# A change to a kernel

A Trainium2 kernel in raw Bass. Each change is traced through the code before it is run; then its result is given, and at the end why.

## The inputs

The reference program's inputs, by name, type and shape:

~~~text
L0_attn_x: float32 [1, 2048, 128]
L0_attn_W1: float32 [128, 512]
L0_attn_b1: float32 [512]
L0_attn_W2: float32 [128, 128]
L0_attn_b2: float32 [128]
L0_attn_gamma: float32 [128]
L0_attn_beta: float32 [128]
L0_ffn_w_gate: float32 [352, 128]
L0_ffn_w_up: float32 [352, 128]
L0_ffn_w_down: float32 [128, 352]
~~~

## The kernel

This version passes the check below.

~~~python
from contextlib import ExitStack
import concourse.bass as bass
from concourse import mybir
F32 = mybir.dt.float32
BF16 = mybir.dt.bfloat16
U32 = mybir.dt.uint32
ALU = mybir.AluOpType
ACT = mybir.ActivationFunctionType
AX_X = mybir.AxisListType.X
P = 128
EPS = 1e-5
BLOCK = 16
FP4_MAX = 6.0
SCALE_MIN = 1e-12
JUST_BELOW = 1.0 - 2.0 ** -22
EXPONENT = 0x7F800000
Q_TERMS = (0, 0, 1, 1, 0, 2)
K_TERMS = (0, 1, 0, 1, 2, 0)
WIDTHS = (512, 512, 512, 256, 256)
class Count:
    def __init__(self):
        self.n = 0
    def next(self):
        self.n += 1
        return self.n
def build(nc, x, W1, b1, W2, b2, gamma, beta, w_gate, w_up, w_down, out):
    _, S, D = x.shape
    FF = w_gate.shape[0]
    HD = 8
    CH = 512
    NCH = S // CH
    KT = S // P
    TPC = CH // P
    SLOTS = 8
    M = 4
    FEAT = 3
    PARTS = 5
    TERMS = len(Q_TERMS)
    RING = 3
    SB = 3
    LAG = 2
    WARM_UP = 8
    KEEP_WARM = {"y": 5, "xqT": 33, "gate": 2, "hqT": 28, "down": 2}
    FT = [(0, P), (P, P), (2 * P, FF - 2 * P)]
    NBF = FF // BLOCK
    NBD = D // BLOCK
    assert D == P and len(FT) == 3 and sum(WIDTHS) == S
    x_v = x[0].rearrange("(t p) d -> p t d", p=P)
    out_v = out[0].rearrange("(t p) d -> p t d", p=P)
    Q0 = [sum(WIDTHS[:c]) for c in range(len(WIDTHS))]
    STEPS = [(c, g, i) for c, w in enumerate(WIDTHS) for g in range(M * w // CH) for i in range(KT)]
    BEGIN = [STEPS.index((c, 0, 0)) for c in range(len(WIDTHS))] + [len(STEPS)]
    M_ORDER = (0, 2, 1, 3)
    def ms(c, g):
        per = CH // WIDTHS[c]
        return M_ORDER[g * per:(g + 1) * per]
    AV = [6 + c % 2 for c in range(len(WIDTHS))]
    def spare_bank(at):
        return 13 - AV[STEPS[at - LAG][0]] if at >= LAG else 7
    PREP_AT = {0: ("k", 3), 1: ("v", 1), 3: ("v", 2), 5: ("v", 3), 8: ("u", 0), 10: ("q", 1), 12: ("u", 1),
               14: ("q", 2), 16: ("u", 2), 18: ("q", 3), 20: ("u", 3), 25: ("w2", 0), 29: ("gate", 0),
               33: ("up", 0), 38: ("down", 0)}
    PAIR_BASE = [67, 97, 131, 161, 195, 213, 231]
    PAIR_JOBS = {0: ("y", 0), 5: ("xqT", 0), 6: ("gate", 0), 7: ("gate", 1), 8: ("up", 0), 9: ("up", 1),
                 14: ("hqT", 0), 15: ("hqT", 1), 16: ("down", 0)}
    JOB_AT = {at: (kind, i, None) for at, (kind, i) in PREP_AT.items()}
    for p, base in enumerate(PAIR_BASE):
        JOB_AT |= {base + d: (kind, i, p) for d, (kind, i) in PAIR_JOBS.items()}
    JOBS = [JOB_AT[at] for at in sorted(JOB_AT)]
    JOB_BANK = [spare_bank(at) for at in sorted(JOB_AT)]
    job_no = {job: k for k, job in enumerate(JOBS)}
    ACT_JOBS = [k for k, (kind, i, p) in enumerate(JOBS)
                if kind in ("k", "q", "v", "u") or (kind == "gate" and p is not None)]
    VEC_JOBS = [k for k in range(len(JOBS)) if k not in ACT_JOBS]
    LAST = len(PAIR_BASE)
    assert 2 * (LAST + 1) == KT
    def pair_chunk(p):
        return max(c for c in range(len(WIDTHS)) if Q0[c] <= 2 * p * P)
    with ExitStack() as ctx:
        def sb(name, shape, dt=F32):
            return ctx.enter_context(nc.sbuf_tensor(name, shape, dt))
        def sem(name):
            return ctx.enter_context(nc.semaphore(name))
        ps = ctx.enter_context(nc.psum_tensor("ps", [P, 8, CH], F32))
        ident = sb("ident", [P, P])
        mean_mat = sb("mean_mat", [P, P])
        ones_row = sb("ones_row", [1, P])
        minus_half = sb("minus_half", [P, 1])
        eps_col = sb("eps_col", [P, 1])
        zeros = sb("zeros", [P, CH], BF16)
        table_probe = sb("table_probe", [P, 1])
        x_sb = sb("x_sb", [P, KT, D])
        w1_sb = sb("w1_sb", [D, 4 * D])
        w1_qk = sb("w1_qk", [D, 2, D])
        b1_col = sb("b1_col", [P, 3])
        BV = 3 * 32
        b1v_rows = sb("b1v_rows", [BV, D])
        b1v_resid = sb("b1v_resid", [BV, D])
        b1v_parts = sb("b1v_parts", [BV, 3, D], BF16)
        ones_bf16 = sb("ones_bf16", [BV, P], BF16)
        w2_sb = sb("w2_sb", [D, D])
        b2_row = sb("b2_row", [1, D])
        gamma_col = sb("gamma_col", [P, 1])
        beta_col = sb("beta_col", [P, 1])
        beta_mat = sb("beta_mat", [P, P])
        w2_gamma = sb("w2_gamma", [D, D])
        w2_centred = sb("w2_centred", [D, D])
        y_bias = sb("y_bias", [P, D])
        wgate_n = sb("wgate_n", [P, 3, D])
        wup_n = sb("wup_n", [P, 3, D])
        wdown_n = sb("wdown_n", [P, FF])
        wgate_t = sb("wgate_t", [D, FF])
        wup_t = sb("wup_t", [D, FF])
        wdown_t = sb("wdown_t", [P, 3, D])
        xT = sb("xT", [D, S])
        feat = sb("feat", [P, FEAT, CH])
        parts = sb("parts", [P, PARTS, 3, CH], BF16)
        uT = sb("uT", [P, S])
        v_sb = sb("v_sb", [P, 2, TPC * D])
        v_pad = sb("v_pad", [P, KT, M, D])
        k_stack = sb("k_stack", [P, SLOTS, S], BF16)
        q_stack = sb("q_stack", [P, SLOTS, S], BF16)
        attn = sb("attn", [P, RING, 2, 2, CH])
        zu = sb("zu", [P, CH])
        class Rows:
            def __init__(self, buffers):
                (self.stats, self.mv, self.ve, self.rstd, self.amax, self.scale, self.rscale, self.x1p,
                 self.x1, self.xn, self.magic, self.gate, self.hqT, self.x2) = buffers
        shapes = {"stats": [P, 6], "mv": [P, 3, 2], "ve": [P, 1], "rstd": [P, 3], "amax": [P, NBF],
                  "scale": [P, NBF], "rscale": [P, NBF], "x1p": [P, D], "x1": [P, D],
                  "xn": [P, FF], "magic": [P, FF], "gate": [P, FF], "hqT": [P, 3, P], "x2": [P, D]}
        ROWS = [Rows([sb(f"{name}_{k}", shape) for name, shape in shapes.items()]) for k in "ab"]
        xqT = sb("xqT", [D, 2, P])
        TAIL_SMALL, TAIL_GATE, TAIL_UP = (6, 7), (0, 4), (1, 5)
        x_loaded = [sem(f"x_loaded{c}") for c in range(NCH)]
        zeros_ready, ident_ready, consts_ready = sem("zeros_ready"), sem("ident_ready"), sem("consts_ready")
        b1k_loaded, b1_loaded = sem("b1k_loaded"), sem("b1_loaded")
        b1v_loaded, b1v_ready = sem("b1v_loaded"), sem("b1v_ready")
        w1_loaded, w_loaded, w1_qk_ready = sem("w1_loaded"), sem("w_loaded"), sem("w1_qk_ready")
        head_mm, head_act = sem("head_mm"), sem("head_act")
        split_done = sem("split_done")
        stack_zeroed, stack_zeroed_early = sem("stack_zeroed"), sem("stack_zeroed_early")
        v_zeroed, v_zeroed_early, v_padded = sem("v_zeroed"), sem("v_zeroed_early"), sem("v_padded")
        stacked = [[sem(f"stacked{n}_{go}") for go in range(3 if n < 5 else 1)] for n in range(2 * NCH)]
        scores_ready, attn_ready = sem("scores_ready"), sem("attn_ready")
        av_done, av_taken = sem("av_done"), sem("av_taken")
        job_made, job_by_act, job_by_vec = sem("job_made"), sem("job_by_act"), sem("job_by_vec")
        w2_ready, wq_ready = sem("w2_ready"), sem("wq_ready")
        vec_order, pool_order = sem("vec_order"), sem("pool_order")
        var_ready, rstd_ready = sem("var_ready"), sem("rstd_ready")
        xq_ready, hq_ready = sem("xq_ready"), sem("hq_ready")
        tail_y, tail_xqT, tail_xqT_copied = sem("tail_y"), sem("tail_xqT"), sem("tail_xqT_copied")
        tail_gate, tail_silu, tail_up = sem("tail_gate"), sem("tail_silu"), sem("tail_up")
        tail_hqT, tail_hqT_copied, tail_down = sem("tail_hqT"), sem("tail_hqT_copied"), sem("tail_down")
        x2_ready, out_written = sem("x2_ready"), [sem(f"out_written{k}") for k in "ab"]
        HEAD = [("xT", 0, 0), ("xT", 1, 1), ("k", 0, 2), ("q", 0, 3), ("xT", 2, 4), ("k", 1, 5), ("xT", 3, 7),
                ("v", 0, 6), ("k", 2, 7)]
        head_last = {job[2]: n for n, job in enumerate(HEAD)}
        head_no = {job[:2]: n for n, job in enumerate(HEAD)}
        SPLITS = [("k", 0), ("q", 0), ("k", 1), ("k", 2), ("k", 3), ("q", 1), ("q", 2), ("q", 3)]
        split_no = {job: n for n, job in enumerate(SPLITS)}
        W_LOADS = 9
        block = ctx.enter_context(nc.Block())
        GOES = (slice(0, None, 4), slice(2, None, 4), slice(1, None, 2))
        def stack(eng, n, go):
            kind, c = SPLITS[n]
            to, terms = (k_stack, K_TERMS) if kind == "k" else (q_stack, Q_TERMS)
            for part in range(3):
                eng.wait_ge(split_done, 3 * n + part + 1)
                for t in (t for t in range(TERMS) if terms[t] == part):
                    eng.dma_start(to[t::8, GOES[go], c * CH:(c + 1) * CH],
                                  parts[GOES[go], n % PARTS, part, :]).then_inc(stacked[n][go], 16)
        def stack_all(eng, n):
            kind, c = SPLITS[n]
            to, terms = (k_stack, K_TERMS) if kind == "k" else (q_stack, Q_TERMS)
            for part in range(3):
                eng.wait_ge(split_done, 3 * n + part + 1)
                for t in (t for t in range(TERMS) if terms[t] == part):
                    eng.dma_start(to[t::8, :, c * CH:(c + 1) * CH],
                                  parts[:, n % PARTS, part, :]).then_inc(stacked[n][0], 16)
        def wait_stack(eng, n, go=0):
            eng.wait_ge(stacked[n][go], 16 * TERMS)
        @block.sync
        def _(sp):
            sp.dma_start(x_sb[:, 0:TPC, :], x_v[:, 0:TPC, :]).then_inc(x_loaded[0], 16)
            sp.dma_start(w1_sb[:, :], W1).then_inc(w1_loaded, 16)
            for c in range(1, NCH):
                tiles = slice(c * TPC, (c + 1) * TPC)
                sp.dma_start(x_sb[:, tiles, :], x_v[:, tiles, :]).then_inc(x_loaded[c], 16)
            sp.wait_ge(zeros_ready, 2)
            for part in range(3):
                sp.dma_start(b1v_rows[32 * part:32 * part + 1, :],
                             b1[D:2 * D].rearrange("(a n) -> a n", a=1)).then_inc(b1v_loaded, 16)
            sp.wait_ge(stack_zeroed_early, 1)
            stack(sp, split_no[("k", 0)], 0)
            sp.wait_ge(stack_zeroed, 1)
            for c in range(1, NCH):
                stack(sp, split_no[("k", c)], 0)
            sp.wait_ge(stack_zeroed, 2)
            for go in (1, 2):
                for c in range(NCH):
                    stack(sp, split_no[("k", c)], go)
            sp.wait_ge(stack_zeroed, 3)
            for c in range(1, NCH):
                stack_all(sp, split_no[("q", c)])
            for n in range(KT):
                sp.wait_ge(x2_ready, n + 1)
                sp.dma_start(out_v[:, n, :], ROWS[n % 2].x2[:, :]).then_inc(out_written[n % 2], 16)
            for k in range(2):
                sp.wait_ge(out_written[k], 16 * (KT // 2))
        @block.gpsimd
        def _(pool):
            order = Count()
            def link(ins):
                ins.then_inc(pool_order, 1)
                pool.wait_ge(pool_order, order.next())
            link(pool.memset(ident[:, :], 0.0))
            pool.affine_select(out=ident[:, :], in_=ident[:, :], compare_op=ALU.not_equal, fill=1.0,
                               base=0, pattern=[[-1, P]], channel_multiplier=1).then_inc(ident_ready, 1)
            with nc.allow_non_contiguous_dma(reason="biases onto partitions"):
                for i in (2, 1):
                    col = b1[(i + 1) * D:(i + 2) * D].rearrange("(h s d a) -> h d s a", h=2, d=HD, a=1)
                    for half in range(2):
                        pool.dma_start(b1_col[half * 64:half * 64 + 64, i:i + 1], col[half]).then_inc(
                            b1k_loaded if i == 2 else b1_loaded, 16)
                pool.dma_start(b1_col[:, 0:1], b1[0:D].rearrange("(p a) -> p a", a=1)).then_inc(b1_loaded, 16)
            k_slots = k_stack[:, :, :].rearrange("p (a m) n -> p a m n", m=M)
            q_slots = q_stack[:, :, :].rearrange("p (a m) n -> p a m n", m=M)
            def zero(to):
                return pool.memset(to, 0.0)
            for a in range(2):
                done = zero(k_slots[:, a, 0, CH:S])
            done.then_inc(stack_zeroed, 1)
            pool.memset(ones_row[:, :], 1.0)
            pool.memset(mean_mat[:, :], 1.0 / D)
            pool.memset(minus_half[:, :], -0.5)
            pool.memset(eps_col[:, :], EPS)
            pool.memset(beta_mat[:, :], 1.0).then_inc(consts_ready, 1)
            pool.wait_ge(stack_zeroed_early, 2)
            stack(pool, split_no[("q", 0)], 0)
            def pad_v(c):
                if c == 0:
                    pool.wait_ge(v_zeroed_early, 1)
                    pool.wait_ge(head_act, head_no[("v", 0)] + 1)
                else:
                    pool.wait_ge(v_zeroed, c)
                    pool.wait_ge(job_by_act, ACT_JOBS.index(job_no[("v", c, None)]) + 1)
                for m in range(M):
                    src = v_sb[:, c % 2, :].rearrange("p (t j n) -> p t j n", t=TPC, j=4)
                    to = v_pad[:, c * TPC:(c + 1) * TPC, m, :].rearrange("p t (j n) -> p t j n", j=4)
                    cols = slice(m * HD, (m + 1) * HD)
                    last = pool.tensor_copy(to[:, :, :, cols], src[:, :, :, cols])
                last.then_inc(v_padded, 1)
            pad_v(0)
            zero(v_pad[:, TPC:2 * TPC, :, :]).then_inc(v_zeroed, 1)
            pad_v(1)
            zero(v_pad[:, 2 * TPC:3 * TPC, :, :]).then_inc(v_zeroed, 1)
            pad_v(2)
            zero(v_pad[:, 3 * TPC:4 * TPC, :, :]).then_inc(v_zeroed, 1)
            pad_v(3)
            for a in range(2):
                for m in range(1, M):
                    zero(q_slots[:, a, m, 0:CH])
                    done = zero(k_slots[:, a, m, :])
            done.then_inc(stack_zeroed, 1)
            pool.wait_ge(stack_zeroed, 2)
            for go in (1, 2):
                stack(pool, split_no[("q", 0)], go)
            for s in range(SLOTS):
                done = zero(q_stack[:, s, CH:S])
            done.then_inc(stack_zeroed, 1)
            loads = [(w2_sb[:, :], W2), (gamma_col[:, :], gamma.rearrange("(p a) -> p a", a=1)),
                     (beta_col[:, :], beta.rearrange("(p a) -> p a", a=1)),
                     (b2_row[:, :], b2.rearrange("(a n) -> a n", a=1))]
            for to, w in ((wgate_n, w_gate), (wup_n, w_up)):
                loads += [(to[:, 0:2, :], w[0:2 * P, :].rearrange("(t p) d -> p t d", p=P)),
                          (to[0:FT[2][1], 2, :], w[2 * P:FF, :])]
            loads.append((wdown_n[:, :], w_down))
            assert len(loads) == W_LOADS
            with nc.allow_non_contiguous_dma(reason="gamma and beta onto partitions"):
                for to, frm in loads:
                    pool.dma_start(to, frm).then_inc(w_loaded, 16)
            var_no = Count()
            for p in range(LAST + 1):
                for which in range(3):
                    for r in ROWS:
                        pool.wait_ge(var_ready, var_no.next())
                        link(pool.tensor_tensor(r.ve[:, :], r.mv[:, which, 1:2], eps_col[:, :], ALU.add))
                        pool.tensor_tensor(r.rstd[:, which:which + 1], r.ve[:, :], minus_half[:, :],
                                           ALU.pow).then_inc(rstd_ready, 1)
        @block.tensor
        def _(pe):
            def mm(to, lhsT, rhs, start=True, stop=True):
                return pe.matmul(to, lhsT, rhs, start=start, stop=stop, skip_group_check=True)
            def project(bank, kind, c):
                w = {"u": w1_sb[:, 0:D], "q": w1_qk[:, 0, :], "k": w1_qk[:, 1, :]}[kind]
                return mm(ps[:, bank, :], w, xT[:, c * CH:(c + 1) * CH])
            def project_v(bank, c):
                for i in range(TPC):
                    to = ps[:, bank, i * P:(i + 1) * P]
                    t = (c * TPC + i) * P
                    mm(to, xT[:, t:t + P], w1_sb[:, D:2 * D], start=(i == 0), stop=False)
                return mm(ps[:, bank, :], ones_bf16[:, :],
                          b1v_parts[:, 0:1, :].broadcast_to([BV, TPC, D]), start=False)
            pe.wait_ge(zeros_ready, 1)
            for _ in range(WARM_UP):
                mm(ps[:, 7, :], zeros[:, 0:P], zeros[:, :])
            pe.wait_ge(ident_ready, 1)
            before = {}
            for n, (kind, c, bank) in enumerate(HEAD):
                if bank in before:
                    pe.wait_ge(head_act, before[bank] + 1)
                before[bank] = n
                if kind == "xT":
                    pe.wait_ge(x_loaded[c], 16)
                    for i in range(TPC):
                        last = pe.transpose(ps[:, bank, i * P:(i + 1) * P], x_sb[:, c * TPC + i, :], ident[:, :])
                else:
                    pe.wait_ge(head_act, head_no[("xT", c)] + 1)
                    if (kind, c) == ("k", 0):
                        pe.wait_ge(w1_qk_ready, 1)
                    if kind == "v":
                        pe.wait_ge(b1v_ready, 1)
                        last = project_v(bank, c)
                    else:
                        last = project(bank, kind, c)
                last.then_inc(head_mm, 1)
            def wait_stacked(c, g, i):
                n_k, n_q = split_no[("k", i // TPC)], split_no[("q", Q0[c] // CH)]
                if c == 0 and g < 3:
                    if i % TPC == 0:
                        wait_stack(pe, n_k, g)
                    if i == 0:
                        wait_stack(pe, n_q, g)
                elif c and g == i == 0 and Q0[c] % CH == 0:
                    wait_stack(pe, n_q)
            def scores(at):
                c, g, i = STEPS[at]
                w = WIDTHS[c]
                wait_stacked(c, g, i)
                for a in range(2):
                    n = 2 * at + a
                    bank = 2 * (n % SB)
                    if n >= SB:
                        pe.wait_ge(attn_ready, n - SB + 1)
                    else:
                        pe.wait_ge(head_act, max(head_last[bank], head_last[bank + 1]) + 1)
                    for k, m in enumerate(ms(c, g)):
                        for half in range(2):
                            rows = slice(64 * half, 64 * half + 64)
                            last = mm(ps[:, bank + half, k * w:(k + 1) * w],
                                      k_stack[rows, M * a + m, i * P:(i + 1) * P],
                                      q_stack[rows, M * a + m, Q0[c]:Q0[c] + w])
                    last.then_inc(scores_ready, 1)
            def times_v(at):
                c, g, i = STEPS[at]
                w = WIDTHS[c]
                pe.wait_ge(attn_ready, 2 * (at + 1))
                if c == g == 0 and i % TPC == 0:
                    pe.wait_ge(v_padded, i // TPC + 1)
                if g == i == 0:
                    wait_spare(AV[c], at + LAG)
                for k, m in enumerate(ms(c, g)):
                    for a in range(2):
                        for half in range(2):
                            cols = slice(32 * (2 * half + a), 32 * (2 * half + a) + 32)
                            last = mm(ps[cols, AV[c], 0:w], v_pad[:, i, m, cols],
                                      attn[:, at % RING, a, half, k * w:(k + 1) * w],
                                      start=(m == M_ORDER[0] and i == 0), stop=(m == M_ORDER[-1] and i == KT - 1))
                last.then_inc(av_done, 1)
            def wait_job(k):
                if k in ACT_JOBS:
                    pe.wait_ge(job_by_act, ACT_JOBS.index(k) + 1)
                else:
                    pe.wait_ge(job_by_vec, VEC_JOBS.index(k) + 1)
            def wait_spare(bank, at):
                ks = [k for k, (a, b) in enumerate(zip(sorted(JOB_AT), JOB_BANK)) if b == bank and a < at]
                if ks:
                    wait_job(ks[-1])
                else:
                    pe.wait_ge(head_act, head_last[bank] + 1)
            def job(at):
                kind, i, p = JOB_AT[at]
                k = job_no[(kind, i, p)]
                bank = JOB_BANK[k]
                if k:
                    wait_job(k - 1)
                else:
                    pe.wait_ge(head_act, head_last[bank] + 1)
                if at >= BEGIN[1] + LAG:
                    pe.wait_ge(av_taken, STEPS[at - LAG][0])
                if p is not None:
                    last = behind(kind, i, p, bank)
                elif kind in ("u", "q", "k"):
                    last = project(bank, kind, i)
                elif kind == "v":
                    last = project_v(bank, i)
                elif kind == "w2":
                    pe.wait_ge(consts_ready, 1)
                    pe.wait_ge(w2_ready, 1)
                    mm(ps[:, bank, 0:D], mean_mat[:, :], w2_gamma[:, :])
                    mm(ps[:, bank, D:2 * D], beta_mat[:, :], w2_sb[:, :], stop=False)
                    last = mm(ps[:, bank, D:2 * D], ones_row[:, :], b2_row[:, :], start=False)
                elif kind == "down":
                    pe.wait_ge(wq_ready, 3)
                    for t, (f0, fn) in enumerate(FT):
                        last = pe.transpose(ps[0:fn, bank, t * P:(t + 1) * P], wdown_n[:, f0:f0 + fn], ident[:, :])
                else:
                    pe.wait_ge(wq_ready, 1 if kind == "gate" else 2)
                    src = wgate_n if kind == "gate" else wup_n
                    for t, (f0, fn) in enumerate(FT):
                        last = pe.transpose(ps[:, bank, f0:f0 + fn], src[0:fn, t, :], ident[0:fn, 0:fn])
                last.then_inc(job_made, 1)
            def y_of(tile, small, off):
                c = pair_chunk(tile // 2)
                z = zu[:, tile * P - Q0[c]:(tile + 1) * P - Q0[c]]
                pe.transpose(ps[:, small, off:off + P], z, ident[:, :])
                return mm(ps[:, small, off + P:off + 2 * P], z, w2_centred[:, :])
            def hqT_of(r, bank):
                for t, (f0, fn) in enumerate(FT):
                    last = pe.transpose(ps[0:fn, bank, t * P:(t + 1) * P], r.xn[:, f0:f0 + fn], ident[:, :])
                return last
            def down_of(r, small, off):
                for t, (f0, fn) in enumerate(FT):
                    last = mm(ps[:, small, off:off + D], r.hqT[0:fn, t, :], wdown_t[0:fn, t, :],
                              start=(t == 0), stop=(t == 2))
                return last
            def behind(kind, i, p, bank):
                if kind == "y":
                    y_of(2 * p, bank, 0)
                    return y_of(2 * p + 1, bank, 2 * P)
                if kind == "xqT":
                    pe.wait_ge(xq_ready, 2 * p + 2)
                    pe.transpose(ps[:, bank, 0:P], ROWS[0].xn[:, 0:D], ident[:, :])
                    return pe.transpose(ps[:, bank, P:2 * P], ROWS[1].xn[:, 0:D], ident[:, :])
                if kind == "gate":
                    return mm(ps[:, bank, 0:FF], xqT[:, i, :], wgate_t[:, :])
                if kind == "up":
                    return mm(ps[:, bank, 0:FF], xqT[:, i, :], wup_t[:, :])
                if kind == "hqT":
                    pe.wait_ge(hq_ready, 2 * p + i + 1)
                    return hqT_of(ROWS[i], bank)
                down_of(ROWS[0], bank, 0)
                return down_of(ROWS[1], bank, P)
            for at in range(len(STEPS)):
                scores(at)
                if at >= LAG:
                    times_v(at - LAG)
                if at in JOB_AT:
                    job(at)
            for at in range(len(STEPS) - LAG, len(STEPS)):
                times_v(at)
            def keep_warm(piece):
                for _ in range(KEEP_WARM.get(piece, 0)):
                    mm(ps[:, 2, :], zeros[:, 0:P], zeros[:, :])
            keep_warm("y")
            pe.wait_ge(av_taken, len(WIDTHS))
            for i in range(2):
                y_of(2 * LAST + i, TAIL_SMALL[i], 0).then_inc(tail_y, 1)
            keep_warm("xqT")
            for i, r in enumerate(ROWS):
                pe.wait_ge(xq_ready, 2 * LAST + i + 1)
                pe.transpose(ps[:, TAIL_SMALL[i], 0:P], r.xn[:, 0:D], ident[:, :]).then_inc(tail_xqT, 1)
            keep_warm("gate")
            for i in range(2):
                pe.wait_ge(tail_xqT_copied, i + 1)
                mm(ps[:, TAIL_GATE[i], 0:FF], xqT[:, i, :], wgate_t[:, :]).then_inc(tail_gate, 1)
            for i in range(2):
                mm(ps[:, TAIL_UP[i], 0:FF], xqT[:, i, :], wup_t[:, :]).then_inc(tail_up, 1)
            keep_warm("hqT")
            for i, r in enumerate(ROWS):
                pe.wait_ge(hq_ready, 2 * LAST + i + 1)
                hqT_of(r, TAIL_GATE[i]).then_inc(tail_hqT, 1)
            keep_warm("down")
            for i, r in enumerate(ROWS):
                pe.wait_ge(tail_hqT_copied, i + 1)
                down_of(r, TAIL_SMALL[i], 0).then_inc(tail_down, 1)
        @block.scalar
        def _(act):
            def silu(to, frm, **kw):
                return act.activation(to, frm, ACT.Silu, **kw)
            act.wait_ge(zeros_ready, 1)
            silu(table_probe[:, :], zeros[:, 0:1])
            def project(kind, c, bank):
                if kind == "v":
                    if c >= 2:
                        act.wait_ge(v_padded, c - 1)
                    return silu(v_sb[:, c % 2, :], ps[:, bank, :])
                if kind == "u":
                    return silu(uT[:, c * CH:(c + 1) * CH], ps[:, bank, :], bias=b1_col[:, 0:1])
                n = split_no[(kind, c)]
                if n >= FEAT:
                    act.wait_ge(split_done, 3 * (n - FEAT + 1))
                return silu(feat[:, n % FEAT, :], ps[:, bank, :],
                            bias=b1_col[:, 1:2] if kind == "q" else b1_col[:, 2:3])
            for n, (kind, c, bank) in enumerate(HEAD):
                act.wait_ge(head_mm, n + 1)
                if kind == "xT":
                    last = act.activation(xT[:, c * CH:(c + 1) * CH], ps[:, bank, :], ACT.Copy)
                else:
                    if (kind, c) == ("k", 0):
                        act.wait_ge(b1k_loaded, 32)
                    elif (kind, c) == ("q", 0):
                        act.wait_ge(b1_loaded, 48)
                    last = project(kind, c, bank)
                last.then_inc(head_act, 1)
            def job(at):
                kind, i, p = JOB_AT[at]
                k = job_no[(kind, i, p)]
                if k not in ACT_JOBS:
                    return
                act.wait_ge(job_made, k + 1)
                if p is None:
                    project(kind, i, JOB_BANK[k]).then_inc(job_by_act, 1)
                else:
                    silu(ROWS[i].gate[:, :], ps[:, JOB_BANK[k], 0:FF]).then_inc(job_by_act, 1)
            for at in range(len(STEPS)):
                for a in range(2):
                    n = 2 * at + a
                    act.wait_ge(scores_ready, n + 1)
                    if a == 0 and at >= RING:
                        act.wait_ge(av_done, at - RING + 1)
                    b = 2 * (n % SB)
                    silu(attn[:, at % RING, a, :, :], ps[:, b:b + 2, :]).then_inc(attn_ready, 1)
                    if a == 0 and at - 1 in JOB_AT:
                        job(at - 1)
            for i in range(2):
                act.wait_ge(tail_xqT, i + 1)
                act.activation(xqT[:, i, :], ps[:, TAIL_SMALL[i], 0:P], ACT.Copy).then_inc(tail_xqT_copied, 1)
            for i, r in enumerate(ROWS):
                act.wait_ge(tail_gate, i + 1)
                silu(r.gate[:, :], ps[:, TAIL_GATE[i], 0:FF]).then_inc(tail_silu, 1)
            for i, r in enumerate(ROWS):
                act.wait_ge(tail_hqT, i + 1)
                fn = FT[2][1]
                act.activation(r.hqT[:, 0:2, :].rearrange("p t n -> p (t n)"), ps[:, TAIL_GATE[i], 0:2 * P], ACT.Copy)
                act.activation(r.hqT[0:fn, 2, :], ps[0:fn, TAIL_GATE[i], 2 * P:3 * P], ACT.Copy).then_inc(
                    tail_hqT_copied, 1)
        @block.vector
        def _(dve):
            order = Count()
            rstd_no = Count()
            def link(ins):
                ins.then_inc(vec_order, 1)
                dve.wait_ge(vec_order, order.next())
            def wait_made(kind, i, p):
                k = job_no[(kind, i, p)]
                dve.wait_ge(job_made, k + 1)
                return JOB_BANK[k]
            def wait_taken(kind, i, p):
                dve.wait_ge(job_by_vec, VEC_JOBS.index(job_no[(kind, i, p)]) + 1)
            def split(kind, c):
                n = split_no[(kind, c)]
                if (kind, c) in head_no:
                    dve.wait_ge(head_act, head_no[(kind, c)] + 1)
                else:
                    dve.wait_ge(job_by_act, ACT_JOBS.index(job_no[(kind, c, None)]) + 1)
                if n >= PARTS:
                    for go in range(3):
                        wait_stack(dve, n - PARTS, go)
                f, p = feat[:, n % FEAT, :], parts[:, n % PARTS, :, :]
                dve.tensor_copy(p[:, 0, :], f).then_inc(split_done, 1)
                dve.wait_ge(split_done, 3 * n + 1)
                link(dve.tensor_tensor(f, f, p[:, 0, :], ALU.subtract))
                dve.tensor_copy(p[:, 1, :], f).then_inc(split_done, 1)
                dve.wait_ge(split_done, 3 * n + 2)
                dve.tensor_tensor(p[:, 2, :], f, p[:, 1, :], ALU.subtract).then_inc(split_done, 1)
            class Blocks:
                def __init__(self, src, dst, nparts, nb, r):
                    def wide(t):
                        return t.unsqueeze(2).broadcast_to([nparts, nb, BLOCK])
                    self.src, self.dst = src, dst
                    self.amax, self.scale = r.amax[0:nparts, 0:nb], r.scale[0:nparts, 0:nb]
                    self.rscale = r.rscale[0:nparts, 0:nb]
                    self.wide_scale, self.wide_rscale = wide(self.scale), wide(self.rscale)
                    self.xn, self.magic = r.xn[0:nparts, 0:nb * BLOCK], r.magic[0:nparts, 0:nb * BLOCK]
                    self.xn_blocks = self.xn.rearrange("p (b k) -> p b k", k=BLOCK)
                    self.step_before = None
            def fp4(tensors, done=None):
                def each(op):
                    for t in tensors:
                        if t.step_before is not None:
                            dve.wait_ge(vec_order, t.step_before)
                        op(t).then_inc(vec_order, 1)
                        t.step_before = order.next()
                each(lambda t: dve.tensor_reduce(t.amax, t.src, AX_X, ALU.max, apply_absolute_value=True))
                each(lambda t: dve.tensor_scalar(t.scale, t.amax, 1.0 / FP4_MAX, SCALE_MIN, ALU.mult, ALU.max))
                each(lambda t: dve.reciprocal(t.rscale, t.scale))
                each(lambda t: dve.scalar_tensor_tensor(out=t.xn_blocks, in0=t.src, scalar=JUST_BELOW,
                                                        in1=t.wide_rscale, op0=ALU.mult, op1=ALU.mult))
                each(lambda t: dve.tensor_scalar(t.magic.bitcast(U32), t.xn.bitcast(U32), EXPONENT, None,
                                                 ALU.bitwise_and))
                each(lambda t: dve.tensor_scalar(t.magic, t.magic, 1.0, 1.5 * 2.0 ** 22, ALU.max, ALU.mult))
                each(lambda t: dve.tensor_tensor(t.xn, t.xn, t.magic, ALU.add))
                each(lambda t: dve.tensor_tensor(t.xn, t.xn, t.magic, ALU.subtract))
                for t in tensors:
                    dve.wait_ge(vec_order, t.step_before)
                    last = dve.tensor_tensor(t.dst, t.xn_blocks, t.wide_scale, ALU.mult)
                    if done is not None:
                        last.then_inc(done, 1)
                return last
            def take_av(c):
                w = WIDTHS[c]
                dve.wait_ge(av_done, BEGIN[c + 1])
                for p in range(LAST):
                    if pair_chunk(p) == c - 1:
                        dve.wait_ge(job_made, job_no[("y", 0, p)] + 1)
                dve.scalar_tensor_tensor(out=zu[:, 0:w], in0=ps[:, AV[c], 0:w], scalar=1.0 / S,
                                         in1=uT[:, Q0[c]:Q0[c] + w], op0=ALU.mult, op1=ALU.mult).then_inc(av_taken, 1)
            def statistics(src, which, r):
                dve.bn_stats(r.stats[:, :], src)
                dve.drain()
                dve.bn_aggr(r.mv[:, which, :], r.stats[:, :]).then_inc(var_ready, 1)
            def normalise(src, to, which, r):
                return dve.tensor_scalar(to, src, r.mv[:, which, 0:1], r.rstd[:, which:which + 1],
                                         ALU.subtract, ALU.mult)
            def y_plus_x(r, y, tile):
                dve.wait_ge(rstd_ready, rstd_no.next())
                return dve.scalar_tensor_tensor(out=r.x1p[:, :], in0=y, scalar=r.rstd[:, 0:1],
                                                in1=x_sb[:, tile, :], op0=ALU.mult, op1=ALU.add)
            def quantised_x():
                tensors = []
                for r in ROWS:
                    dve.wait_ge(rstd_ready, rstd_no.next())
                    link(normalise(r.x1p[:, :], r.x1[:, :], 1, r))
                    tensors.append(Blocks(r.x1[:, :].rearrange("p (b k) -> p b k", k=BLOCK),
                                          r.xn[:, 0:D].rearrange("p (b k) -> p b k", k=BLOCK), P, NBD, r))
                fp4(tensors, xq_ready)
            def quantised_h():
                fp4([Blocks(r.gate[:, :].rearrange("p (b k) -> p b k", k=BLOCK),
                            r.xn[:, :].rearrange("p (b k) -> p b k", k=BLOCK), P, NBF, r) for r in ROWS], hq_ready)
            def finish(p):
                for i, r in enumerate(ROWS):
                    dve.wait_ge(rstd_ready, rstd_no.next())
                    if p:
                        dve.wait_ge(out_written[i], 16 * p)
                    normalise(r.x1p[:, :], r.x2[:, :], 2, r).then_inc(x2_ready, 1)
            def to_quantised_x(p):
                bank = wait_made("y", 0, p)
                for i, r in enumerate(ROWS):
                    statistics(ps[:, bank, 2 * i * P:(2 * i + 1) * P], 0, r)
                link(y_plus_x(ROWS[0], ps[:, bank, P:2 * P], 2 * p))
                y_plus_x(ROWS[1], ps[:, bank, 3 * P:4 * P], 2 * p + 1).then_inc(job_by_vec, 1)
                statistics(ROWS[0].x1p[:, :], 1, ROWS[0])
                wait_taken("y", 0, p)
                statistics(ROWS[1].x1p[:, :], 1, ROWS[1])
                quantised_x()
            def copy_xqT(p):
                bank = wait_made("xqT", 0, p)
                dve.tensor_copy(xqT[:, :, :].rearrange("d i n -> d (i n)"), ps[:, bank, 0:2 * P]).then_inc(job_by_vec, 1)
            def to_quantised_h(p):
                for i, r in enumerate(ROWS):
                    bank = wait_made("up", i, p)
                    dve.wait_ge(job_by_act, ACT_JOBS.index(job_no[("gate", i, p)]) + 1)
                    dve.tensor_tensor(r.gate[:, :], r.gate[:, :], ps[:, bank, 0:FF], ALU.mult).then_inc(job_by_vec, 1)
                wait_taken("up", 1, p)
                quantised_h()
            def copy_hqT(p):
                fn = FT[2][1]
                for i, r in enumerate(ROWS):
                    bank = wait_made("hqT", i, p)
                    dve.tensor_copy(r.hqT[:, 0:2, :].rearrange("p t n -> p (t n)"), ps[:, bank, 0:2 * P])
                    dve.tensor_copy(r.hqT[0:fn, 2, :], ps[0:fn, bank, 2 * P:3 * P]).then_inc(job_by_vec, 1)
            def to_out(p):
                bank = wait_made("down", 0, p)
                link(dve.tensor_tensor(ROWS[0].x1p[:, :], ps[:, bank, 0:D], ROWS[0].x1[:, :], ALU.add))
                dve.tensor_tensor(ROWS[1].x1p[:, :], ps[:, bank, D:2 * D], ROWS[1].x1[:, :],
                                  ALU.add).then_inc(job_by_vec, 1)
                statistics(ROWS[0].x1p[:, :], 2, ROWS[0])
                wait_taken("down", 0, p)
                statistics(ROWS[1].x1p[:, :], 2, ROWS[1])
                finish(p)
            k_slots = k_stack[:, :, :].rearrange("p (a m) n -> p a m n", m=M)
            q_slots = q_stack[:, :, :].rearrange("p (a m) n -> p a m n", m=M)
            dve.memset(zeros[:, :], 0.0).then_inc(zeros_ready, 1)
            dve.memset(b1v_rows[:, :], 0.0).then_inc(zeros_ready, 1)
            dve.memset(ones_bf16[:, :], 1.0)
            dve.memset(k_slots[:, 0, 0, 0:CH], 0.0)
            dve.memset(k_slots[:, 1, 0, 0:CH], 0.0).then_inc(stack_zeroed_early, 1)
            dve.memset(q_slots[:, 0, 0, 0:CH], 0.0)
            dve.memset(q_slots[:, 1, 0, 0:CH], 0.0).then_inc(stack_zeroed_early, 1)
            dve.memset(v_pad[:, 0:TPC, :, :], 0.0).then_inc(v_zeroed_early, 1)
            dve.wait_ge(w1_loaded, 16)
            for i in (1, 0):
                src = w1_sb[:, (2 + i) * D:(3 + i) * D].rearrange("k (h s d) -> k h d s", h=2, d=HD)
                for half in range(2):
                    to = w1_qk[:, i, half * 64:half * 64 + 64].rearrange("k (d s) -> k d s", d=HD)
                    last = dve.tensor_copy(to, src[:, half, :, :])
            last.then_inc(w1_qk_ready, 1)
            dve.wait_ge(b1v_loaded, 3 * 16)
            link(dve.tensor_copy(b1v_parts[:, 0, :], b1v_rows[:, :]))
            link(dve.tensor_tensor(b1v_resid[:, :], b1v_rows[:, :], b1v_parts[:, 0, :], ALU.subtract))
            link(dve.tensor_copy(b1v_parts[:, 1, :], b1v_resid[:, :]))
            link(dve.tensor_tensor(b1v_parts[:, 2, :], b1v_resid[:, :], b1v_parts[:, 1, :], ALU.subtract))
            dve.tensor_copy(b1v_parts[32:33, 0, :], b1v_parts[32:33, 1, :])
            dve.tensor_copy(b1v_parts[64:65, 0, :], b1v_parts[64:65, 2, :]).then_inc(b1v_ready, 1)
            for job in SPLITS[0:5]:
                split(*job)
            dve.wait_ge(w_loaded, 16 * W_LOADS)
            dve.wait_ge(consts_ready, 1)
            dve.tensor_scalar(w2_gamma[:, :], w2_sb[:, :], gamma_col[:, 0:1], None, ALU.mult)
            dve.tensor_scalar(beta_mat[:, :], beta_mat[:, :], beta_col[:, 0:1], None, ALU.mult).then_inc(w2_ready, 1)
            def quantise_rows(w):
                blocks = w[:, 0:2, :].rearrange("p t (b k) -> p (t b) k", k=BLOCK)
                link(fp4([Blocks(blocks, blocks, P, 2 * NBD, ROWS[0])]))
                fn = FT[2][1]
                blocks = w[0:fn, 2, :].rearrange("p (b k) -> p b k", k=BLOCK)
                fp4([Blocks(blocks, blocks, fn, NBD, ROWS[0])], wq_ready)
            quantise_rows(wgate_n)
            split("q", 1)
            quantise_rows(wup_n)
            split("q", 2)
            split("q", 3)
            blocks = wdown_n[:, :].rearrange("p (b k) -> p b k", k=BLOCK)
            fp4([Blocks(blocks, blocks, P, NBF, ROWS[0])], wq_ready)
            bank = wait_made("w2", 0, None)
            dve.tensor_tensor(w2_centred[:, :], w2_gamma[:, :], ps[:, bank, 0:D], ALU.subtract)
            dve.tensor_copy(y_bias[:, :], ps[:, bank, D:2 * D]).then_inc(job_by_vec, 1)
            wait_taken("w2", 0, None)
            dve.tensor_tensor(x_sb[:, :, :], x_sb[:, :, :], y_bias[:, :].unsqueeze(1).broadcast_to([P, KT, D]),
                              ALU.add)
            bank = wait_made("gate", 0, None)
            dve.tensor_copy(wgate_t[:, :], ps[:, bank, 0:FF]).then_inc(job_by_vec, 1)
            bank = wait_made("up", 0, None)
            dve.tensor_copy(wup_t[:, :], ps[:, bank, 0:FF]).then_inc(job_by_vec, 1)
            bank = wait_made("down", 0, None)
            dve.tensor_copy(wdown_t[:, 0:2, :].rearrange("p t n -> p (t n)"), ps[:, bank, 0:2 * P])
            fn = FT[2][1]
            dve.tensor_copy(wdown_t[0:fn, 2, :], ps[0:fn, bank, 2 * P:3 * P]).then_inc(job_by_vec, 1)
            for at in range(BEGIN[1], len(STEPS)):
                if at - LAG in BEGIN:
                    take_av(BEGIN.index(at - LAG) - 1)
                for p, base in enumerate(PAIR_BASE):
                    if at == base:
                        to_quantised_x(p)
                    elif at == base + 5:
                        copy_xqT(p)
                    elif at == base + 9:
                        to_quantised_h(p)
                    elif at == base + 15:
                        copy_hqT(p)
                    elif at == base + 16:
                        to_out(p)
            take_av(len(WIDTHS) - 1)
            for i, r in enumerate(ROWS):
                dve.wait_ge(tail_y, i + 1)
                statistics(ps[:, TAIL_SMALL[i], 0:P], 0, r)
            for i, r in enumerate(ROWS):
                link(y_plus_x(r, ps[:, TAIL_SMALL[i], P:2 * P], 2 * LAST + i))
                statistics(r.x1p[:, :], 1, r)
            quantised_x()
            for i, r in enumerate(ROWS):
                dve.wait_ge(tail_silu, i + 1)
                dve.wait_ge(tail_up, i + 1)
                link(dve.tensor_tensor(r.gate[:, :], r.gate[:, :], ps[:, TAIL_UP[i], 0:FF], ALU.mult))
            quantised_h()
            for i, r in enumerate(ROWS):
                dve.wait_ge(tail_down, i + 1)
                link(dve.tensor_tensor(r.x1p[:, :], ps[:, TAIL_SMALL[i], 0:D], r.x1[:, :], ALU.add))
                statistics(r.x1p[:, :], 2, r)
            finish(LAST)
_INS = ["L0_attn_x", "L0_attn_W1", "L0_attn_b1", "L0_attn_W2", "L0_attn_b2", "L0_attn_gamma", "L0_attn_beta",
        "L0_ffn_w_gate", "L0_ffn_w_up", "L0_ffn_w_down"]
def kernel(**inputs):
    import numpy as np
    import concourse.bacc as bacc
    from concourse.bass_utils import run_bass_kernel_spmd
    nc = bacc.Bacc("TRN2", target_bir_lowering=False, num_devices=1)
    arrays, args = {}, []
    for name in _INS:
        a = np.ascontiguousarray(inputs[name])
        arrays[f"in_{name}"] = a
        args.append(nc.dram_tensor(f"in_{name}", a.shape, mybir.dt.from_np(a.dtype), kind="ExternalInput").ap())
    shape = inputs["L0_attn_x"].shape
    out = nc.dram_tensor("out", shape, F32, kind="ExternalOutput").ap()
    build(nc, *args, out)
    r = run_bass_kernel_spmd(nc, [arrays], core_ids=[0])
    return r.results[0]["out"]
~~~

## The check

Each version is built for the chip and then run in the instruction-level simulator with its race detector on. The run must end, and the outputs must be finite and agree with the reference within bounds. A version can fail by a data race, a semaphore race, a deadlock, NaN or inf, wrong values, a read of memory that it has not written, or a refusal by the build. The simulator fills memory that was never written with NaN and refuses most reads of bytes that still belong to an earlier tile.

## Change 1, to the kernel above

~~~diff
--- before.py
+++ after.py
@@ -16,7 +16,7 @@
 EXPONENT = 0x7F800000
 Q_TERMS = (0, 0, 1, 1, 0, 2)
 K_TERMS = (0, 1, 0, 1, 2, 0)
-WIDTHS = (512, 512, 512, 256, 256)
+WIDTHS = (256,) * 8
 class Count:
     def __init__(self):
         self.n = 0
@@ -58,9 +58,9 @@
     def spare_bank(at):
         return 13 - AV[STEPS[at - LAG][0]] if at >= LAG else 7
     PREP_AT = {0: ("k", 3), 1: ("v", 1), 3: ("v", 2), 5: ("v", 3), 8: ("u", 0), 10: ("q", 1), 12: ("u", 1),
-               14: ("q", 2), 16: ("u", 2), 18: ("q", 3), 20: ("u", 3), 25: ("w2", 0), 29: ("gate", 0),
-               33: ("up", 0), 38: ("down", 0)}
-    PAIR_BASE = [67, 97, 131, 161, 195, 213, 231]
+               14: ("q", 2), 16: ("u", 2), 18: ("q", 3), 20: ("u", 3), 25: ("w2", 0), 28: ("gate", 0),
+               30: ("up", 0), 38: ("down", 0)}
+    PAIR_BASE = [45, 68, 100, 132, 164, 196, 228]
     PAIR_JOBS = {0: ("y", 0), 5: ("xqT", 0), 6: ("gate", 0), 7: ("gate", 1), 8: ("up", 0), 9: ("up", 1),
                  14: ("hqT", 0), 15: ("hqT", 1), 16: ("down", 0)}
     JOB_AT = {at: (kind, i, None) for at, (kind, i) in PREP_AT.items()}
~~~

### Trace

1. The diff, in order.
 - `WIDTHS = (256,) * 8`: eight query chunks. It touches STEPS, BEGIN, Q0, `ms`, AV (banks 6/7), the stack waits, zu and the av_taken counts.
 - PREP_AT: gate moves 29 to 28 and up moves 33 to 30; down stays at 38.
 - PAIR_BASE becomes 45, 68, 100, 132, 164, 196, 228: the job steps and their banks.

2. Shapes. KT = 16 and M*w/CH = 2 groups, so a chunk takes 32 steps. There are 8*32 = 256 steps, as before (3*64 + 2*32). BEGIN = 0, 32, 64, ..., 256. The sum of widths is 2048, so the assert holds. Scores banks still fill: two heads of 256 columns per 512.

3. Heads per group. `per = CH // WIDTHS[c]` = 2, so group 0 holds m = (0, 2) and group 1 holds m = (1, 3). At width 512 chunk 0 took one head per group: 0, 2, 1, 3.

4. Do the stack waits still cover those heads? `GOES = (slice(0, None, 4), slice(2, None, 4), slice(1, None, 2))` fills slots 0,4, then 2,6, then 1,3,5,7. In chunk 0, `wait_stack(pe, n_k, g)` and `wait_stack(pe, n_q, g)` wait for go = g. Group 0 waits for go 0 only, yet reads `k_stack[rows, M * a + m, ...]` with m = 2, slots 2 and 6, which go 1 fills. Group 1 waits for go 1 but reads slots 1,3,5,7, which go 2 fills; g = 2 no longer occurs in chunk 0.

5. Could another wait order slots 2 and 6 before step 0? DVE's early memsets cover only `k_slots[:, 0, 0, ...]`, `k_slots[:, 1, 0, ...]` and the same for q: m = 0. Pool's first zeroing is also m = 0. Slot m = 2 is first written by `for m in range(1, M): zero(q_slots[:, a, m, 0:CH])` and the k memset beside it, after `pad_v(3)`. That call waits for the ACT job ("v", 3), which PE makes at step 5, after scores(5). So scores(0) to scores(5) necessarily read slots 2 and 6 before their first write, on every schedule: 64 rows by 128 columns of k and 64 by 256 of q.

6. What follows? Those bytes are NaN-filled, and the matmuls of scores(0) take them as operands. Steps 6 to 15 read slot 6 with nothing ordering them against Pool's memset and the go 1 DMAs: a data race as well, but reached later than step 0.

7. Is a head-stage fault earlier? HEAD, its banks and SPLITS are unchanged. Steps before 28 keep their jobs, and with at-LAG in chunk 0 their bank is 7, as before. Nothing new precedes scores(0).

8. Job 38: `if at >= BEGIN[1] + LAG: pe.wait_ge(av_taken, STEPS[at - LAG][0])`. The threshold falls from 66 to 34, and STEPS[36] is in chunk 1, so PE waits for av_taken >= 1 before making "down". The first increment is in `take_av(0)`, in DVE's loop. Before that loop stands `bank = wait_made("down", 0, None)`, which waits for this very job. PE and DVE wait on each other: a certain deadlock at step 38 if the run gets that far.

9. The pair bases. Base 45: STEPS[43] is chunk 1, so av_taken >= 1 covers pair 0 from chunk 0. Base 68: STEPS[66] is chunk 2, covering tiles 2,3 of chunk 1. Base 228: STEPS[226] is chunk 7, covering pair 6 of chunk 6. `take_av(1)` at 66 waits for y of pair 0, made at 45. These dependencies agree.

10. Later query stacks: `Q0[c] % CH == 0` holds at c = 2, 4, 6 (steps 64, 128, 192) and waits for q1 to q3; odd chunks use the same half-filled block already waited for. That holds.

11. Ranking. The never-written read at step 0 is certain and comes first; the unordered accesses at steps 6 to 15 come next, then the deadlock at step 38. The first failure could be named a NaN or a race, depending on what reports it, but its root is a matmul operand nobody has written. Forecast: the run fails on reading unwritten k_stack/q_stack slots 2 and 6.

Verdict before the run: it reads memory that it has not written, or goes out of bounds (chance of passing: 2 in 100).

### Result

The version read memory that it had not written, or went out of bounds.

~~~text
RuntimeError: Attempt to read data for sbuf tensor k_stack (id: 41) accessed memory that's uninitialized
~~~

## Trying a fix

Step 5 found it: `k_stack` (id: 41) is unwritten at slots 2 and 6. Waiting for go 1 alone would deadlock behind `pad_v(3)`, so even slots need early zeroing and stacking as one go. Step 8's deadlock needs `down` before step 34.

~~~diff
--- before.py
+++ after.py
@@ -60,5 +60,5 @@
     PREP_AT = {0: ("k", 3), 1: ("v", 1), 3: ("v", 2), 5: ("v", 3), 8: ("u", 0), 10: ("q", 1), 12: ("u", 1),
                14: ("q", 2), 16: ("u", 2), 18: ("q", 3), 20: ("u", 3), 25: ("w2", 0), 28: ("gate", 0),
-               30: ("up", 0), 38: ("down", 0)}
+               30: ("up", 0), 32: ("down", 0)}
     PAIR_BASE = [45, 68, 100, 132, 164, 196, 228]
     PAIR_JOBS = {0: ("y", 0), 5: ("xqT", 0), 6: ("gate", 0), 7: ("gate", 1), 8: ("up", 0), 9: ("up", 1),
@@ -142,5 +142,5 @@
         stack_zeroed, stack_zeroed_early = sem("stack_zeroed"), sem("stack_zeroed_early")
         v_zeroed, v_zeroed_early, v_padded = sem("v_zeroed"), sem("v_zeroed_early"), sem("v_padded")
-        stacked = [[sem(f"stacked{n}_{go}") for go in range(3 if n < 5 else 1)] for n in range(2 * NCH)]
+        stacked = [[sem(f"stacked{n}_{go}") for go in range(2 if n < 5 else 1)] for n in range(2 * NCH)]
         scores_ready, attn_ready = sem("scores_ready"), sem("attn_ready")
         av_done, av_taken = sem("av_done"), sem("av_taken")
@@ -162,5 +162,5 @@
         W_LOADS = 9
         block = ctx.enter_context(nc.Block())
-        GOES = (slice(0, None, 4), slice(2, None, 4), slice(1, None, 2))
+        GOES = (slice(0, None, 2), slice(1, None, 2))
         def stack(eng, n, go):
             kind, c = SPLITS[n]
@@ -198,7 +198,6 @@
                 stack(sp, split_no[("k", c)], 0)
             sp.wait_ge(stack_zeroed, 2)
-            for go in (1, 2):
-                for c in range(NCH):
-                    stack(sp, split_no[("k", c)], go)
+            for c in range(NCH):
+                stack(sp, split_no[("k", c)], 1)
             sp.wait_ge(stack_zeroed, 3)
             for c in range(1, NCH):
@@ -230,5 +229,5 @@
                 return pool.memset(to, 0.0)
             for a in range(2):
-                done = zero(k_slots[:, a, 0, CH:S])
+                done = zero(k_slots[:, a, 0::2, CH:S])
             done.then_inc(stack_zeroed, 1)
             pool.memset(ones_row[:, :], 1.0)
@@ -260,11 +259,10 @@
             pad_v(3)
             for a in range(2):
-                for m in range(1, M):
+                for m in range(1, M, 2):
                     zero(q_slots[:, a, m, 0:CH])
                     done = zero(k_slots[:, a, m, :])
             done.then_inc(stack_zeroed, 1)
             pool.wait_ge(stack_zeroed, 2)
-            for go in (1, 2):
-                stack(pool, split_no[("q", 0)], go)
+            stack(pool, split_no[("q", 0)], 1)
             for s in range(SLOTS):
                 done = zero(q_stack[:, s, CH:S])
@@ -328,5 +326,5 @@
             def wait_stacked(c, g, i):
                 n_k, n_q = split_no[("k", i // TPC)], split_no[("q", Q0[c] // CH)]
-                if c == 0 and g < 3:
+                if c == 0:
                     if i % TPC == 0:
                         wait_stack(pe, n_k, g)
@@ -557,5 +555,5 @@
                     dve.wait_ge(job_by_act, ACT_JOBS.index(job_no[(kind, c, None)]) + 1)
                 if n >= PARTS:
-                    for go in range(3):
+                    for go in range(2):
                         wait_stack(dve, n - PARTS, go)
                 f, p = feat[:, n % FEAT, :], parts[:, n % PARTS, :, :]
@@ -676,8 +674,8 @@
             dve.memset(b1v_rows[:, :], 0.0).then_inc(zeros_ready, 1)
             dve.memset(ones_bf16[:, :], 1.0)
-            dve.memset(k_slots[:, 0, 0, 0:CH], 0.0)
-            dve.memset(k_slots[:, 1, 0, 0:CH], 0.0).then_inc(stack_zeroed_early, 1)
-            dve.memset(q_slots[:, 0, 0, 0:CH], 0.0)
-            dve.memset(q_slots[:, 1, 0, 0:CH], 0.0).then_inc(stack_zeroed_early, 1)
+            dve.memset(k_slots[:, 0, 0::2, 0:CH], 0.0)
+            dve.memset(k_slots[:, 1, 0::2, 0:CH], 0.0).then_inc(stack_zeroed_early, 1)
+            dve.memset(q_slots[:, 0, 0::2, 0:CH], 0.0)
+            dve.memset(q_slots[:, 1, 0::2, 0:CH], 0.0).then_inc(stack_zeroed_early, 1)
             dve.memset(v_pad[:, 0:TPC, :, :], 0.0).then_inc(v_zeroed_early, 1)
             dve.wait_ge(w1_loaded, 16)
~~~

Go 0 now carries the even slots of group 0 and go 1 the odd slots of group 1, each zeroed before its DMAs. Both goes keep their 96 counts. Job `down` at step 32 uses bank 7 without an `av_taken` wait, and chunk 1 waits for its copy. The pair banks still alternate against `AV`. The main risks are the strided memsets and a missed ordering in the earlier pair schedule; neither appears in the recount. Chance of passing: 87 in 100.

The patched version passed the check.

The run confirms that the patches together pass; none was tried alone, and the patched version was not run on a chip. The patch cures the fault and keeps eight chunks of 256, giving up the smaller first go. The try's "needs `down` before step 34" is too strong: `take_av(0)` placed before `wait_made("down", 0, None)` would break that cycle too, another place to mend. Nor do the even slots need to be one go: two goes, both zeroed and stacked early, would serve if PE waited for both before group 0.

## Why change 1 failed

The rule comes from the code: each read of a slot set must be ordered after the memsets and DMAs that fill it, by PE's own wait or through another engine's. Width 512 protected the passing kernel: one head per group, in the order 0, 2, 1, 3.

A chip is harmed: stale bytes enter the scores, and step 38 then hangs (not run). The patched version lacks that hang: `down` is made at step 32, below `BEGIN[1] + LAG` = 34.

The trace in hindsight. The forecast was right, by the real cause. Steps 3 to 5 decided it.

Step 10 gives a wrong reason: "the same half-filled block already waited for". PE has no stack wait for go 2: chunk 0 has only g = 0 and 1, and chunk 1 has `Q0[c] % CH` = 256, so no wait. Chunk 1's query reads are ordered all the same: DVE's `split("q", 2)` waits for every go of q0 before DVE takes job "w2", and PE waits for that job in its job of step 28. What is unguarded is chunk 0's group 1: from step 16 it reads slots 1, 3, 5 and 7 after waiting only for go 1, a race with the go 2 DMAs that the ranking in step 11 leaves out. The key blocks k2 and k3 stay unguarded there in chunk 1 too, since no `split` waits for their goes.

The first run settles which report came first, left open in step 11. The race of steps 6 to 15 and the deadlock of step 38 were not reached in it; both follow from the printed lines. The pass of the patched version, which removes both, does not test either alone.

To carry over. When a width change regroups the heads a step reads, list the slots each group reads and find for each the wait, the reader's own or one reached through another engine, that orders the read after the writes. Then check that the writer of those slots does not itself wait on a later step of the reader.
